# A change to a kernel

A Trainium2 kernel in Tile for eight cores. Each change is traced through the code before it is run; then its result is given, and at the end why.

## The inputs

From the reference program:

~~~python
kernel_name = 'mk_conv_seq_d2_conv_nchw512_f4ee38'
~~~

The reference program's inputs, by name, type and shape, before any split over the cores:

~~~text
x: bfloat16 [8, 512, 32, 32]
L0_conv_gn_weight: bfloat16 [512]
L0_conv_gn_bias: bfloat16 [512]
L0_conv_w_qkv: bfloat16 [1536, 512]
L0_conv_b_qkv: bfloat16 [1536]
L0_conv_w_proj: bfloat16 [512, 512]
L0_conv_b_proj: bfloat16 [512]
L1_conv_gamma: bfloat16 [512]
L1_conv_beta: bfloat16 [512]
L1_conv_q_w: bfloat16 [512, 512]
L1_conv_q_b: bfloat16 [512]
L1_conv_k_w: bfloat16 [512, 512]
L1_conv_k_b: bfloat16 [512]
L1_conv_v_w: bfloat16 [512, 512]
L1_conv_v_b: bfloat16 [512]
L1_conv_p_w: bfloat16 [512, 512]
L1_conv_p_b: bfloat16 [512]
~~~

## The kernel

This version passes the check below.

~~~python
from collections import deque
from contextlib import ExitStack
from concourse import bass, mybir
from concourse.libnrt import PhysicalAddress, logical_to_physical_core_id
from concourse.kernels.custom_comms.operand import get_peer_info
ET = mybir.EngineType
AF = mybir.ActivationFunctionType
OP = mybir.AluOpType
BF = mybir.dt.bfloat16
F32 = mybir.dt.float32
I32 = mybir.dt.int32
T = 1024
C = 512
LIM_LO = 2.0 ** -40
LIM_HI = 2.0 ** 40
def input_shard_spec():
    eight = ("core_a", "core_b", "hbm")
    return {"x": (eight, None, None, None), "L0_conv_w_proj": (eight, None), "L1_conv_k_w": (None, eight), "L1_conv_p_w": (eight, None)}
def make_identity(nc, t):
    nc.gpsimd.memset(t, 1.0)
    nc.gpsimd.affine_select(out=t, in_=t, pattern=[[-1, 128]], compare_op=OP.is_equal, fill=0.0, base=0, channel_multiplier=1)
def make_blocks(nc, t, size, value):
    n = 128 // size
    v = t.rearrange("p (g i) -> p g i", i=size)
    nc.gpsimd.memset(t, value)
    nc.gpsimd.affine_select(out=v, in_=v, pattern=[[-size, n], [0, size]], compare_op=OP.is_ge, fill=0.0, base=0, channel_multiplier=1)
    nc.gpsimd.affine_select(out=v, in_=v, pattern=[[size, n], [0, size]], compare_op=OP.is_ge, fill=0.0, base=size - 1, channel_multiplier=-1)
def kernel(tc, ins, outs):
    nc = tc.nc
    out = outs[0]
    ov = out.rearrange("b (ct p) h w -> p b ct (h w)", p=128)
    x_d = ins["x"].rearrange("b (ct p) h w -> p (b ct) (h w)", p=128)
    CH = 256
    NCH = T // CH
    with ExitStack() as es:
        const = es.enter_context(tc.tile_pool(name="const", bufs=1))
        work = es.enter_context(tc.tile_pool(name="work", bufs=1))
        pp = es.enter_context(tc.tile_pool(name="pp", bufs=2))
        pc = es.enter_context(tc.tile_pool(name="pc", bufs=2))
        small = es.enter_context(tc.tile_pool(name="small", bufs=4))
        psS = es.enter_context(tc.tile_pool(name="psS", bufs=3, space=bass.MemoryType.PSUM))
        psM = es.enter_context(tc.tile_pool(name="psM", bufs=2, space=bass.MemoryType.PSUM))
        es.enter_context(tc.manual_schedule(engines={ET.PE, ET.DVE, ET.Activation}))
        x = work.tile([128, 4, T], BF, name="x")
        for ct in range(4):
            (nc.sync if ct % 2 == 0 else nc.scalar).dma_start(out=x[:, ct], in_=x_d[:, ct])
        bq = ins["L0_conv_b_qkv"].rearrange("(hp h2 three j) -> three hp h2 j", h2=2, three=3, j=64)
        GW, GB, BQ, BP, GAM, BET, QB, VB2, PB, BV = range(10)
        names = {GW: "L0_conv_gn_weight", GB: "L0_conv_gn_bias", BP: "L0_conv_b_proj", GAM: "L1_conv_gamma", BET: "L1_conv_beta",
                 QB: "L1_conv_q_b", VB2: "L1_conv_v_b", PB: "L1_conv_p_b"}
        rows_a = const.tile([12, 128], BF, name="rows_a")
        rows_b = const.tile([28, 128], BF, name="rows_b")
        def load_vec(eng, i):
            dst = rows_a[4 * i:4 * i + 4, :] if i < 3 else rows_b[4 * i - 12:4 * i - 8, :]
            if i in names:
                eng.dma_start(out=dst, in_=ins[names[i]].rearrange("(a b) -> a b", b=128))
            else:
                eng.dma_start(out=dst.rearrange("a (h2 j) -> a h2 j", h2=2), in_=bq[0 if i == BQ else 2])
        load_vec(nc.sync, GW)
        load_vec(nc.sync, GB)
        load_vec(nc.sync, BQ)
        wr = work.tile([128, 4, C], BF, name="wr")
        nc.sync.dma_start(out=wr[:], in_=ins["L0_conv_w_qkv"].rearrange("(h x) c -> x h c", x=192)[0:128, 0:4])
        own = work.tile([128, C], BF, name="own")
        ownp = work.tile([64, C], BF, name="ownp")
        pid = nc.sync.partition_id()
        wown = ins["L0_conv_w_qkv"]
        nc.sync.dma_start(out=own[0:64], in_=wown[bass.ds(pid * 192 + 128, 64), :])
        nc.sync.dma_start(out=own[64:128], in_=wown[bass.ds((pid // 2) * 192 + (pid % 2) * 64 + 768, 64), :])
        nc.sync.dma_start(out=ownp[:], in_=ins["L0_conv_w_proj"][:, :])
        warm = const.tile([128, 512], BF, name="warm")
        nc.vector.memset(warm[:], 0.0)
        warmx = const.tile([128, 1], F32, name="warmx")
        nc.scalar.activation(warmx[:], warm[:, 0:1], AF.Exp)
        ident = const.tile([128, 128], BF, name="ident")
        make_identity(nc, ident[:])
        m16 = const.tile([128, 128], F32, name="m16")
        make_blocks(nc, m16[:], 16, 1.0 / 16)
        mhalf = const.tile([128, 4], F32, name="mhalf")
        nc.gpsimd.memset(mhalf[:], -0.5)
        m64 = const.tile([128, 128], F32, name="m64")
        make_blocks(nc, m64[:], 64, 1.0 / 64 / T)
        ones = const.tile([128, 128], BF, name="ones")
        nc.gpsimd.memset(ones[:], 1.0)
        mine = const.tile([128, 640], BF, name="mine")
        nc.gpsimd.memset(mine[:, 512:640], 0.0)
        vt = [work.tile([128, 8, 65], BF, name=f"vt{i}") for i in range(8)]
        for sb in range(8):
            nc.gpsimd.memset(vt[sb][:, :, 64:65], 1.0)
        def spin(n):
            ps = psS.tile([128, 512], F32, tag="S", name="spin")
            for i in range(n):
                nc.tensor.matmul(ps[:], lhsT=warm[:, 0:128], rhs=warm[:], start=True, stop=True)
        mine_a = work.tile([128, 4, 192], BF, name="mine_a", tag="r_L1_conv_q_w")
        every_a = work.tile([128, 8, 4 * 192], BF, name="every_a")
        ea = every_a[:].rearrange("p r (ct i) -> p r ct i", i=192)
        wT = [work.tile([128, 4, C], BF, name=f"wT{k}") for k in range(2)]
        wpT = work.tile([128, 4, C], BF, name="wpT")
        def flip_w(hp):
            ps = psS.tile([128, 2, 4, 128], BF, tag="S", name="tps")
            for e in range(2):
                for ct in range(4):
                    nc.tensor.transpose(ps[:, e, ct], wr[:, 2 * hp + e, ct * 128:(ct + 1) * 128], ident[:])
            def evac():
                for k in range(2):
                    nc.scalar.copy(wT[k][:, :, hp * 128:hp * 128 + 128].rearrange("p ct (e j) -> p e ct j", e=2), ps[:, :, :, 64 * k:64 * k + 64])
            return evac
        def flip_own():
            ps = psS.tile([128, 4, 192], BF, tag="S", name="ops")
            for ct in range(4):
                nc.tensor.transpose(ps[:, ct, 0:128], own[:, ct * 128:(ct + 1) * 128], ident[:])
                nc.tensor.transpose(ps[:, ct, 128:192], ownp[:, ct * 128:(ct + 1) * 128], ident[:64, :64])
            nc.scalar.copy(mine_a[:], ps[:])
        def gather_a():
            with tc.collective(replica_groups=[list(range(8))], shared_outs=[every_a[:]], sems=1) as cg:
                cg.remote_dma_broadcast_einops(every_a[:], mine_a[:].rearrange("p a b -> p (a b)"), remote_sem=cg.sems[0], repeat="R p f -> S p R f")
                cg.wait_inc(cg.sems[0], 16, acquire=[every_a[:]])
            for k in range(2):
                nc.gpsimd.tensor_copy(wT[k][:, :, 256:512].rearrange("p ct (h i) -> p ct h i", h=4),
                                      ea.rearrange("p (h k) ct i -> p k ct h i", k=2)[:, k, :, :, 64:128])
            nc.gpsimd.tensor_copy(wpT[:].rearrange("p ct (r i) -> p ct r i", r=8), ea[:, :, :, 128:192].rearrange("p r ct i -> p ct r i"))
        def affine(st, w, b):
            g = psM.tile([128, 4, 2], F32, tag="m", name="gps")
            gf = g[:].rearrange("p a b -> p (a b)")
            nc.tensor.matmul(gf, lhsT=m16[:], rhs=st[:].rearrange("p a b -> p (a b)"), start=True, stop=True)
            nc.tensor.transpose(vps[:], rows_a[:], ident[:12, :12])
            var = small.tile([128, 4], F32, name="var")
            gs = small.tile([128, 4, 2], F32, name="gs")
            nc.vector.tensor_copy(gs[:], g[:])
            nc.vector.tensor_tensor(var[:], gs[:, :, 0], gs[:, :, 0], OP.mult)
            nc.vector.tensor_tensor(var[:], gs[:, :, 1], var[:], OP.subtract)
            rs = small.tile([128, 4], F32, name="rs")
            nc.vector.tensor_scalar(var[:], in0=var[:], scalar1=0.0, scalar2=1e-5, op0=OP.max, op1=OP.add)
            nc.gpsimd.tensor_tensor(rs[:], var[:], mhalf[:, 0:4], OP.pow)
            late()
            flip_own()
            spin(4)
            nc.vector.tensor_copy(va[:].rearrange("p a b -> p (a b)"), vps[:])
            a = small.tile([128, 4], F32, name="a_g1")
            d = small.tile([128, 4], F32, name="d_g1")
            mw = small.tile([128, 4], F32, name="mw")
            nc.vector.tensor_tensor(mw[:], gs[:, :, 0], w, OP.mult)
            nc.vector.tensor_tensor(a[:], rs[:], w, OP.mult)
            nc.vector.tensor_tensor(d[:], rs[:], mw[:], OP.mult)
            nc.vector.tensor_tensor(d[:], b, d[:], OP.subtract)
            return a, d
        st1 = const.tile([128, 4, 2], F32, name="st1")
        junk = work.tile([128, T], BF, name="junk")
        va = const.tile([128, 3, 4], F32, name="va")
        vps = psM.tile([128, 12], BF, tag="m", name="vps")
        nc.scalar.activation(junk[:], x[:, 1], AF.Identity, scale=1.0 / T, accum_out=st1[:, 1, 0:1])
        nc.scalar.activation(junk[:], x[:, 1], AF.Square, scale=1.0 / 32, accum_out=st1[:, 1, 1:2])
        half3 = small.tile([128, 2], F32, name="half3")
        nc.scalar.activation(junk[:, 0:512], x[:, 3, 0:512], AF.Identity, scale=1.0 / T, accum_out=half3[:, 0:1])
        nc.scalar.activation(junk[:, 0:512], x[:, 3, 0:512], AF.Square, scale=1.0 / 32, accum_out=half3[:, 1:2])
        bs = {ct: small.tile([128, 2, 6], F32, name=f"bs{ct}") for ct in (0, 2, 3)}
        ag = {ct: small.tile([128, 2], F32, name=f"ag{ct}") for ct in (0, 2, 3)}
        m2 = small.tile([128, 1], F32, name="m2")
        def bn(ct, k):
            nc.vector.bn_stats(bs[ct][:, k], x[:, ct, k * 512:(k + 1) * 512])
        def agg(ct):
            nc.vector.bn_aggr(ag[ct][:], bs[ct][:].rearrange("p a b -> p (a b)"))
        def moments(ct):
            nc.vector.tensor_copy(st1[:, ct, 0:1], ag[ct][:, 0:1])
            nc.vector.scalar_tensor_tensor(st1[:, ct, 1:2], in0=ag[ct][:, 0:1], scalar=ag[ct][:, 0:1], in1=ag[ct][:, 1:2], op0=OP.mult, op1=OP.add)
        bn(0, 0)
        bn(0, 1)
        bn(2, 0)
        agg(0)
        bn(2, 1)
        moments(0)
        nc.vector.bn_stats(bs[3][:, 0], x[:, 3, 512:1024])
        agg(2)
        nc.vector.bn_aggr(ag[3][:], bs[3][:, 0])
        moments(2)
        nc.vector.scalar_tensor_tensor(m2[:], in0=ag[3][:, 0:1], scalar=ag[3][:, 0:1], in1=ag[3][:, 1:2], op0=OP.mult, op1=OP.add)
        nc.vector.scalar_tensor_tensor(st1[:, 3, 0:1], in0=ag[3][:, 0:1], scalar=0.5, in1=half3[:, 0:1], op0=OP.mult, op1=OP.add)
        nc.vector.scalar_tensor_tensor(st1[:, 3, 1:2], in0=m2[:], scalar=0.5, in1=half3[:, 1:2], op0=OP.mult, op1=OP.add)
        spin(12)
        flip_w(0)()
        late = flip_w(1)
        a1, d1 = affine(st1, va[:, GW], va[:, GB])
        gather_a()
        wks = work.tile([128, 4, 64], BF, name="wks")
        wps = work.tile([64, C], BF, name="wps")
        def load_w(name):
            t = work.tile([128, 4, C], BF, name="r_" + name)
            nc.sync.dma_start(out=t[:], in_=ins[name].rearrange("(ot p) c -> p ot c", p=128))
            return t
        for i in (BET, GAM, QB, VB2, BV, BP, PB):
            load_vec(nc.sync, i)
        w_qr = load_w("L1_conv_q_w")
        nc.sync.dma_start(out=wks[:], in_=ins["L1_conv_k_w"].rearrange("(ot p) c -> p ot c", p=128))
        nc.sync.dma_start(out=wps[:], in_=ins["L1_conv_p_w"][:, :])
        w_vr = load_w("L1_conv_v_w")
        h = work.tile([128, 4, T], BF, name="h")
        for th in range(2):
            cols = slice(th * 512, (th + 1) * 512)
            for ct in range(3):
                nc.vector.tensor_scalar(h[:, ct, cols], in0=x[:, ct, cols], scalar1=a1[:, ct:ct + 1], scalar2=d1[:, ct:ct + 1], op0=OP.mult, op1=OP.add)
            nc.scalar.activation(h[:, 3, cols], x[:, 3, cols], AF.Identity, scale=a1[:, 3:4], bias=d1[:, 3:4])
        q = [work.tile([128, T], BF, name=f"q{i}") for i in range(4)]
        k_ = [work.tile([128, T], BF, name=f"k{i}") for i in range(4)]
        aT = work.tile([128, 8, C], BF, name="aT")
        a_ = work.tile([128, 4, T], BF, name="a_")
        rall = const.tile([128, 72], F32, name="rall")
        rl0 = rall[:, 0:64].rearrange("p (a b) -> p a b", b=4)
        rl1 = rall[:, 64:72].rearrange("p (a b) -> p a b", b=2)
        rls = []
        def g_qk(hp, w, th):
            dst = (q if w == 0 else k_)[hp]
            ps = psM.tile([128, 512], F32, tag="m", name="qps")
            for ct in range(4):
                nc.tensor.matmul(ps[:], lhsT=wT[w][:, ct, hp * 128:(hp + 1) * 128], rhs=h[:, ct, th * 512:(th + 1) * 512], start=ct == 0, stop=ct == 3)
                if ct < 3:
                    yield
            if w == 1 and hp == 0:
                nc.scalar.copy(dst[:, th * 512:(th + 1) * 512], ps[:])
            elif w == 1:
                nc.vector.tensor_copy(dst[:, th * 512:(th + 1) * 512], ps[:])
            else:
                nc.vector.tensor_scalar(dst[:, th * 512:(th + 1) * 512], in0=ps[:], scalar1=va[:, BQ, hp:hp + 1], scalar2=None, op0=OP.add)
        def g_v(sb):
            ps = psM.tile([128, 512], F32, tag="m", name="vps2")
            for ct in range(4):
                nc.tensor.matmul(ps[:], lhsT=h[:, ct, sb * 128:(sb + 1) * 128], rhs=ea[:, :, ct, 0:64], start=ct == 0, stop=ct == 3)
                if ct < 3:
                    yield
            nc.vector.tensor_copy(vt[sb][:, :, 0:64], ps[:].rearrange("p (a b) -> p a b", b=64))
        def score(g):
            hp, th, sb = g // 16, g % 16 // 8, g % 8
            if g % 16 == 0:
                P[hp] = pp.tile([128, 2, 8, T], BF, tag="P", name="P")
            S = psS.tile([128, 2, 512], F32, tag="S", name="S")
            for e in range(2):
                nc.tensor.matmul(S[:, e], lhsT=k_[hp][64 * e:64 * e + 64, sb * 128:(sb + 1) * 128],
                                 rhs=q[hp][64 * e:64 * e + 64, th * 512:(th + 1) * 512], start=True, stop=True)
            nc.scalar.activation(P[hp][:, :, sb, th * 512:(th + 1) * 512], S[:], AF.Exp, scale=0.125)
        def g_av(hp, e, half):
            head = 2 * hp + e
            ps = psM.tile([128, 4, 65], F32, tag="m", name="avps")
            for i in range(4):
                tb = half * 4 + i
                for sb in range(8):
                    nc.tensor.matmul(ps[:, i], lhsT=P[hp][:, e, sb, tb * 128:(tb + 1) * 128], rhs=vt[sb][:, head], start=sb == 0, stop=sb == 7)
                if i < 3:
                    yield
            r = rl0[:, 2 * head + half]
            nc.vector.reciprocal(r, ps[:, :, 64])
            nc.vector.tensor_tensor(aT[:, half * 4:half * 4 + 4, head * 64:head * 64 + 64], ps[:, :, 0:64],
                                    r.unsqueeze(2).broadcast_to([128, 4, 64]), OP.mult)
        P = [None] * 4
        qk_half = lambda *a: list(g_qk(*a))
        v_proj = lambda *a: list(g_v(*a))
        attend = lambda *a: list(g_av(*a))
        def flip(hp, half, act=False):
            tp = psM.tile([128, 512], BF, tag="m", name="atp")
            for i in range(4):
                nc.tensor.transpose(tp[:, i * 128:(i + 1) * 128], aT[:, half * 4 + i, hp * 128:(hp + 1) * 128], ident[:])
            (nc.scalar.copy if act else nc.vector.tensor_copy)(a_[:, hp, half * 512:(half + 1) * 512], tp[:])
        every = work.tile([128, 8, 640], BF, name="every")
        M_t = work.tile([128, 4, C], BF, name="M", tag="wr")
        M = [M_t[:, 0:2], M_t[:, 2:4]]
        brow = const.tile([1, 2, C], BF, name="brow")
        vec = const.tile([128, 7, 4], F32, name="vec")
        vecb = const.tile([128, 7, 4], BF, name="vecb")
        raw = const.tile([128, 2, 4, 64], BF, name="raw")
        wpsT = const.tile([128, 4, 64], BF, name="wpsT")
        def vectors():
            ps = psM.tile([128, 28], BF, tag="m", name="vps2")
            nc.tensor.transpose(ps[:], rows_b[:], ident[:28, :28])
            nc.vector.tensor_copy(vec[:].rearrange("p a b -> p (a b)"), ps[:])
            nc.vector.tensor_copy(vecb[:].rearrange("p a b -> p (a b)"), ps[:])
        def col(i):
            return vec[:, i - 3]
        def colb(i, ct):
            return vecb[:, i - 3, ct:ct + 1]
        def flip_p():
            ps = psM.tile([128, 4, 64], BF, tag="m", name="pps")
            for mt in range(4):
                nc.tensor.transpose(ps[:, mt], wps[:, mt * 128:(mt + 1) * 128], ident[:64, :64])
            nc.vector.tensor_copy(wpsT[:], ps[:])
        def g_fold(i, l, r):
            ps = psM.tile([128, 4, 64], F32, tag="m", name="fps")
            for cb in range(4):
                for ot in range(4):
                    nc.tensor.matmul(ps[:, cb], lhsT=l[:, ot, cb * 128:(cb + 1) * 128], rhs=r[:, ot], start=ot == 0, stop=ot == 3)
                if cb % 2 == 0:
                    yield
            nc.vector.tensor_copy(raw[:, i], ps[:])
            nc.vector.tensor_tensor(mine[:, 256 * i:256 * i + 256].rearrange("p (a b) -> p a b", b=64), ps[:],
                                    col(GAM).unsqueeze(2).broadcast_to([128, 4, 64]), OP.mult)
        def fold_bias():
            ps = psM.tile([1, 2, 64], F32, tag="m", name="rps")
            for i, (b, w) in enumerate(((QB, wks), (VB2, wpsT))):
                for ct in range(4):
                    nc.tensor.matmul(ps[:, i], lhsT=colb(b, ct), rhs=w[:, ct], start=ct == 0, stop=False)
                for ct in range(4):
                    nc.tensor.matmul(ps[:, i], lhsT=colb(BET, ct), rhs=raw[:, i, ct], start=False, stop=ct == 3)
            nc.vector.tensor_copy(mine[0:1, 512:640], ps[:].rearrange("p a b -> p (a b)"))
        def gather():
            with tc.collective(replica_groups=[list(range(8))], shared_outs=[every[:]], sems=1) as cg:
                cg.remote_dma_broadcast_einops(every[:], mine[:], remote_sem=cg.sems[0], repeat="R p f -> S p R f")
                cg.wait_inc(cg.sems[0], 16, acquire=[every[:]])
        b0 = const.tile([128, 4], F32, name="b0")
        b1 = const.tile([128, 4], F32, name="b1")
        ub = const.tile([128, 4], F32, name="ub")
        def carried():
            ps = psM.tile([128, 4], F32, tag="m", name="bps")
            for ob in range(4):
                for ct in range(4):
                    nc.tensor.matmul(ps[:, ob:ob + 1], lhsT=wpT[:, ct, ob * 128:(ob + 1) * 128], rhs=colb(BV, ct), start=ct == 0, stop=ct == 3)
            nc.vector.tensor_tensor(b0[:], ps[:], col(BP), OP.add)
        def spread():
            for i in range(2):
                nc.gpsimd.tensor_copy(M[i][:].rearrange("p ct (r i) -> p r ct i", i=64), every[:, :, 128 * i:128 * i + 128].rearrange("p r (ct i) -> p r ct i", i=64))
            nc.gpsimd.tensor_copy(brow[:].rearrange("p b (r i) -> p r b i", i=64), every[0:1, :, 512:640].rearrange("p r (b i) -> p r b i", i=64))
        def gathered_bias():
            ps = psM.tile([128, 2, 4], F32, tag="m", name="gbps")
            for i in range(2):
                for cb in range(4):
                    nc.tensor.matmul(ps[:, i, cb:cb + 1], lhsT=brow[:, i, cb * 128:(cb + 1) * 128], rhs=ones[0:1, 0:1], start=True, stop=True)
            nc.vector.tensor_tensor(ub[:], ps[:, 0], col(GAM), OP.mult)
            nc.vector.tensor_tensor(b1[:], ps[:, 1], col(PB), OP.add)
        for w in range(2):
            qk_half(0, w, 0)
        qk_half(0, 1, 1)
        qk = lambda *a: ("b", lambda: g_qk(*a))
        vp = lambda sb: ("b", lambda: g_v(sb))
        av = lambda *a: ("b", lambda: g_av(*a))
        fd = lambda *a: ("b", lambda: g_fold(*a))
        fl = lambda hp, half: ("s", lambda: flip(hp, half))
        def publish():
            fold_bias()
            gather()
            spread()
        order = deque([
            qk(0, 0, 1), vp(0), vp(1), vp(2), vp(3), vp(4), qk(1, 0, 0), qk(1, 1, 0), vp(5), qk(1, 1, 1), vp(6), vp(7), qk(1, 0, 1),
            av(0, 0, 0), av(0, 1, 0), av(0, 0, 1), fl(0, 0), qk(2, 0, 0), qk(2, 1, 0), av(0, 1, 1),
            qk(2, 1, 1), fl(0, 1), av(1, 0, 0), qk(2, 0, 1), av(1, 1, 0), av(1, 0, 1), fl(1, 0), qk(3, 0, 0), qk(3, 1, 0), av(1, 1, 1), qk(3, 1, 1), fl(1, 1),
            av(2, 0, 0), ("s", vectors), qk(3, 0, 1), av(2, 1, 0), ("s", flip_p), av(2, 0, 1), fd(0, w_qr, wks), fl(2, 0), av(2, 1, 1), fd(1, w_vr, wpsT), fl(2, 1),
            av(3, 0, 0), ("s", publish), av(3, 1, 0), ("s", carried)])
        now = None
        def step():
            nonlocal now
            while now is None:
                if not order:
                    return False
                kind, f = order.popleft()
                if kind == "s":
                    smalls.append(f)
                else:
                    now = f()
            if next(now, 0) is None:
                return True
            now = None
            return True
        smalls = deque()
        quota, spent = 0.0, 0
        share = 2.45
        for g0 in range(0, 64, 3):
            for g in range(g0, min(g0 + 3, 64)):
                score(g)
                quota += share
            while spent < quota and step():
                spent += 1
            if smalls:
                smalls.popleft()()
                quota -= 1
        while step() or smalls:
            while smalls:
                smalls.popleft()()
        x1 = work.tile([128, 4, T], BF, name="x1")
        xb = work.tile([128, 4, T], BF, name="xb", tag="x")
        h2 = work.tile([128, 4, T], BF, name="h2", tag="h")
        u = work.tile([128, 4, T], BF, name="u", tag="aT")
        sAB = const.tile([128, 4, 2, 2], F32, name="sAB")
        pr = {}
        added = {(1, 1), (2, 1), (3, 1)}
        def proj(ob, th, cts, addx=False):
            if (ob, th) not in pr:
                if (ob, th) == (1, 1):
                    pr[ob, th] = psM.tile([128, 512], F32, tag="m", name="pps")[:]
                elif th:
                    pr[ob, th] = psS.tile([128, 512], F32, tag="S", name="pps")[:]
                else:
                    both = psS.tile([128, 2, 512], F32, tag="S", name="pps")
                    pr[ob, th], pr[ob + 1, th] = both[:, 0], both[:, 1]
            cols = slice(th * 512, (th + 1) * 512)
            if addx:
                nc.tensor.matmul(pr[ob, th], lhsT=ident[:], rhs=x[:, ob, cols], start=True, stop=False)
            for ct in cts:
                nc.tensor.matmul(pr[ob, th], lhsT=wpT[:, ct, ob * 128:(ob + 1) * 128], rhs=a_[:, ct, cols], start=ct == 0 and (ob, th) not in added, stop=ct == 3)
        def finish0(ob, th, mode=0):
            cols = slice(th * 512, (th + 1) * 512)
            sa, sb = sAB[:, ob, th, 0:1], sAB[:, ob, th, 1:2]
            if mode == 2:
                nc.scalar.activation(x1[:, ob, cols], pr[ob, th], AF.Identity, bias=b0[:, ob:ob + 1], accum_out=sa)
                nc.scalar.activation(junk[:, cols], pr[ob, th], AF.Square, bias=b0[:, ob:ob + 1], accum_out=sb)
                return
            nc.vector.scalar_tensor_tensor(x1[:, ob, cols], in0=pr[ob, th], scalar=b0[:, ob:ob + 1], in1=x[:, ob, cols], op0=OP.add, op1=OP.add, accum_out=sa)
            if mode == 1:
                nc.vector.scalar_tensor_tensor(junk[:, 0:512], in0=x1[:, ob, cols], scalar=1.0, in1=x1[:, ob, cols], op0=OP.mult, op1=OP.mult, accum_out=sb)
            else:
                nc.scalar.activation(junk[:, cols], x1[:, ob, cols], AF.Square, accum_out=sb)
        rs2 = {}
        def stats2(o):
            g = psM.tile([128, 2, 2], F32, tag="m", name="gps2")
            for th in range(2):
                nc.tensor.matmul(g[:], lhsT=m64[:], rhs=sAB[:, o:o + 2, th], start=th == 0, stop=th == 1)
            gs = small.tile([128, 2, 2], F32, name="gs2")
            nc.vector.tensor_copy(gs[:], g[:])
            var = small.tile([128, 2], F32, name="var2")
            nc.vector.tensor_tensor(var[:], gs[:, :, 0], gs[:, :, 0], OP.mult)
            nc.vector.tensor_tensor(var[:], gs[:, :, 1], var[:], OP.subtract)
            rs = small.tile([128, 2], F32, name="rs2")
            nc.vector.tensor_scalar(var[:], in0=var[:], scalar1=0.0, scalar2=1e-5, op0=OP.max, op1=OP.add)
            nc.gpsimd.tensor_tensor(rs[:], var[:], mhalf[:, 0:2], OP.pow)
            for i in range(2):
                rs2[o + i] = gs[:, i, 0:1], rs[:, i:i + 1]
        def apply2(ob):
            m, rs = rs2[ob]
            for th in range(2):
                cols = slice(th * 512, (th + 1) * 512)
                nc.vector.tensor_scalar(h2[:, ob, cols], in0=x1[:, ob, cols], scalar1=m, scalar2=rs, op0=OP.subtract, op1=OP.mult)
        for ob in range(2):
            proj(ob, 0, (0, 1, 2))
        flip(3, 0)
        attend(3, 0, 1)
        proj(0, 0, (3,))
        proj(1, 0, (3,))
        finish0(0, 0)
        finish0(1, 0)
        attend(3, 1, 1)
        proj(2, 0, (0, 1, 2, 3))
        proj(3, 0, (0, 1, 2, 3))
        flip(3, 1, act=True)
        finish0(2, 0)
        finish0(3, 0)
        proj(1, 1, (0, 1, 2), addx=True)
        proj(0, 1, (0, 1, 2))
        proj(1, 1, (3,))
        proj(0, 1, (3,))
        finish0(0, 1, 1)
        finish0(1, 1, 2)
        proj(2, 1, (0, 1, 2, 3), addx=True)
        stats2(0)
        finish0(2, 1, 2)
        proj(3, 1, (0, 1, 2, 3), addx=True)
        finish0(3, 1, 2)
        gathered_bias()
        spin(2)
        apply2(0)
        apply2(1)
        ut = {}
        def u_part(cb, th, cts):
            if (cb, th) not in ut:
                if cb < 3:
                    if (cb, 0) not in ut:
                        both = psS.tile([128, T], F32, tag="S", name="ups")
                        ut[cb, 0], ut[cb, 1] = both[:, 0:512], both[:, 512:1024]
                else:
                    ut[cb, th] = psM.tile([128, 512], F32, tag="m", name="ups2")[:]
            for ct in cts:
                nc.tensor.matmul(ut[cb, th], lhsT=M[ct // 2][:, ct % 2, cb * 128:(cb + 1) * 128], rhs=h2[:, ct, th * 512:(th + 1) * 512], start=ct == 0, stop=ct == 3)
        def u_all(cbs, cts):
            for cb in cbs:
                for th in range(2):
                    u_part(cb, th, cts)
        def u_out(cb, th, eng):
            cols = slice(th * 512, (th + 1) * 512)
            if eng == 0:
                nc.scalar.activation(u[:, cb, cols], ut[cb, th], AF.Identity, bias=ub[:, cb:cb + 1], scale=col(GAM)[:, cb:cb + 1])
            else:
                nc.vector.tensor_scalar(u[:, cb, cols], in0=ut[cb, th], scalar1=col(GAM)[:, cb:cb + 1], scalar2=ub[:, cb:cb + 1], op0=OP.mult, op1=OP.add)
        u_all((0, 1, 2), (0,))
        stats2(2)
        u_all((0, 1, 2), (1,))
        apply2(2)
        u_all((3,), (0, 1))
        apply2(3)
        u_all((0, 1, 2, 3), (2,))
        for cb in (3, 0, 1, 2):
            for th in range(2):
                u_part(cb, th, (3,))
            for th in range(2):
                u_out(cb, th, th)
        vn = [work.tile([128, C], BF, name=f"vn{i}", tag=f"vt{i}") for i in range(8)]
        def vn_proj(sb):
            ps = psM.tile([128, 512], F32, tag="m", name="nps")
            for ct in range(4):
                nc.tensor.matmul(ps[:], lhsT=h2[:, ct, sb * 128:(sb + 1) * 128], rhs=every[:, :, 256 + ct * 64:320 + ct * 64], start=ct == 0, stop=ct == 3)
            if sb % 2:
                nc.vector.tensor_copy(vn[sb][:], ps[:])
            else:
                nc.scalar.copy(vn[sb][:], ps[:])
        scale2 = float(C) ** -0.5
        grp = T // CH
        def scores1(ci, Pc, sg):
            S = psS.tile([128, grp, CH], F32, tag="S", name="S1")
            for i in range(grp):
                sb = sg * grp + i
                for ct in range(4):
                    nc.tensor.matmul(S[:, i], lhsT=h2[:, ct, sb * 128:(sb + 1) * 128], rhs=u[:, ct, ci * CH:(ci + 1) * CH], start=ct == 0, stop=ct == 3)
            nc.scalar.activation(Pc[:, sg * grp:(sg + 1) * grp], S[:], AF.Exp, scale=scale2)
        recv = [pp.tile([128, NCH // 2, 8, 4, CH], BF, tag="P", name="recv") for _ in range(2)]
        flag = const.tile([1, 8], I32, name="flag")
        flags = const.tile([1, 8, 8], I32, name="flags")
        nc.gpsimd.memset(flag[:], 0)
        ccs = ExitStack()
        cc = ccs.enter_context(tc.collective(replica_groups=[list(range(8))], shared_outs=[r[:] for r in recv] + [flags[:]], sems=2 * NCH + 4))
        ys = [work.tile([128, 4, CH], BF, name=f"y{ci}", tag=f"q{ci}") for ci in range(NCH)]
        def send(ci):
            cols = slice(ci * CH, (ci + 1) * CH)
            rv = recv[ci // 2][:, ci % 2]
            y = ys[ci]
            last = ci + 1 == NCH
            groups = [(ob, ob + 1) for ob in range(4)] if last else [(0, 2), (2, 3), (3, 4)] if ci + 2 == NCH else [(0, 2), (2, 4)]
            s0 = 2 * ci + last
            for arm in tc.SwitchCoreId([ET.Pool, ET.SP], n=128):
                rank = arm.logical % 8
                PA = lambda l: PhysicalAddress.from_phys(logical_to_physical_core_id(l, arm.node_id_4), node_id=arm.node_id_4)
                dst = PA(arm.logical - rank)
                if rank:
                    p = get_peer_info(arm.pa, dst)
                    for i, (o0, o1) in enumerate(groups):
                        cc.remote_dma(rv[:, rank, o0:o1], y[:, o0:o1], remote_sem=cc.sems[s0 + i], pid=p.peer_pid, routing_id=p.peer_routing_id, dma_engine_mask=p.peer_dma_mask)
                else:
                    if ci == 0:
                        cc.wait_entry_barrier(synchronizes=[])
                    tot = sum(get_peer_info(PA(arm.logical + j), dst).peer_dma_mask.bit_count() for j in range(1, 8))
                    for i, (o0, o1) in enumerate(groups):
                        if not last or i == 0:
                            for a, b in groups if last else [(o0, o1)]:
                                nc.sync.dma_start(out=ov[:, 0, a:b, cols], in_=y[:, a:b])
                        cc.wait_inc(cc.sems[s0 + i], tot, acquire=[rv[:, :, o0:o1]])
                        for ob in range(o0, o1):
                            nc.sync.dma_start(out=ov[:, 1:8, ob, cols], in_=rv[:, 1:8, ob])
        def rowsum1(Pc):
            lp = psS.tile([128, 2], F32, tag="S", name="lps")
            for i in range(2):
                for sb in range(8):
                    nc.tensor.matmul(lp[:, i:i + 1], lhsT=Pc[:, sb, i * 128:(i + 1) * 128], rhs=ones[:, 0:1], start=sb == 0, stop=sb == 7)
            r = rl1[:, len(rls)]
            rls.append(r)
            nc.vector.reciprocal(r, lp[:])
            dg = small.tile([128, 2, 128], BF, name="dg", bufs=2)
            for i in range(2):
                nc.vector.tensor_scalar(dg[:, i], in0=ident[:], scalar1=r[:, i:i + 1], scalar2=None, op0=OP.mult)
            return dg
        def spread1(dg):
            ps = psS.tile([128, CH], F32, tag="S", name="rbps")
            nc.tensor.matmul(ps[:], lhsT=ones[:], rhs=dg[:].rearrange("p a b -> p (a b)"), start=True, stop=True)
            rl = small.tile([128, CH], F32, name="rl", bufs=2)
            nc.scalar.copy(rl[:], ps[:])
            return rl
        def raise_flag():
            hi = small.tile([128, 1], F32, name="hi")
            nc.vector.tensor_reduce(hi[:], rall[:], axis=mybir.AxisListType.X, op=OP.max)
            lo = small.tile([128, 1], F32, name="lo")
            nc.vector.tensor_reduce(lo[:], rall[:], axis=mybir.AxisListType.X, op=OP.min)
            ok = small.tile([128, 1], F32, name="ok")
            nc.vector.tensor_scalar(ok[:], in0=lo[:], scalar1=LIM_LO, scalar2=None, op0=OP.is_ge)
            nc.vector.scalar_tensor_tensor(ok[:], in0=hi[:], scalar=LIM_HI, in1=ok[:], op0=OP.is_le, op1=OP.mult)
            bad = small.tile([128, 1], BF, name="bad")
            nc.vector.tensor_scalar(bad[:], in0=ok[:], scalar1=-1.0, scalar2=1.0, op0=OP.mult, op1=OP.add)
            return bad
        def send_flag(bad):
            ps = psS.tile([1, 1], F32, tag="S", name="badps")
            nc.tensor.matmul(ps[:], lhsT=bad[:], rhs=ones[:, 0:1], start=True, stop=True)
            nc.vector.tensor_copy(flag[:, 0:1], ps[:])
        def attend1(ci, Pc, rl, ob, mid=None):
            ps = psM.tile([128, CH], F32, tag="m", name="ops")
            for sb in range(8):
                nc.tensor.matmul(ps[:], lhsT=vn[sb][:, ob * 128:(ob + 1) * 128], rhs=Pc[:, sb], start=sb == 0, stop=sb == 7)
            if mid is not None:
                rl = spread1(mid)
            tmp = small.tile([128, CH], BF, name="tmp")
            nc.vector.tensor_tensor(tmp[:], ps[:], rl[:], OP.mult)
            nc.vector.tensor_tensor(ys[ci][:, ob], tmp[:], xb[:, ob, ci * CH:(ci + 1) * CH], OP.add)
            return rl
        Pc = [pc.tile([128, 8, CH], BF, tag="Pc", name="Pc")]
        for sb in range(4):
            vn_proj(sb)
        scores1(0, Pc[0], 0)
        scores1(0, Pc[0], 1)
        vn_proj(4)
        vn_proj(5)
        dg = rowsum1(Pc[0])
        vn_proj(6)
        vn_proj(7)
        rl = spread1(dg)
        for ob in range(4):
            nc.vector.tensor_scalar(xb[:, ob], in0=x1[:, ob], scalar1=b1[:, ob:ob + 1], scalar2=None, op0=OP.add)
        for ci in range(NCH):
            more = ci + 1 < NCH
            if more:
                Pc.append(pc.tile([128, 8, CH], BF, tag="Pc", name="Pc"))
                if ci + 2 < NCH:
                    scores1(ci + 1, Pc[ci + 1], 0)
            rl = attend1(ci, Pc[ci], rl, 0, None if more else dg)
            attend1(ci, Pc[ci], rl, 1)
            if ci + 2 == NCH:
                scores1(ci + 1, Pc[ci + 1], 0)
            if not more:
                send_flag(bad)
            if more and ci + 2 < NCH:
                scores1(ci + 1, Pc[ci + 1], 1)
            attend1(ci, Pc[ci], rl, 2)
            if ci + 2 == NCH:
                scores1(ci + 1, Pc[ci + 1], 1)
            elif more:
                dg = rowsum1(Pc[ci + 1])
            attend1(ci, Pc[ci], rl, 3)
            if ci + 2 == NCH:
                dg = rowsum1(Pc[ci + 1])
            elif more:
                rl = spread1(dg)
            if ci + 2 == NCH:
                bad = raise_flag()
            send(ci)
        cc.remote_dma_broadcast_einops(flags[:], flag[:], remote_sem=cc.sems[2 * NCH + 3], repeat="R p f -> S p R f")
        cc.wait_inc(cc.sems[2 * NCH + 3], 16, acquire=[flags[:]])
        ccs.close()
        anybad = const.tile([1, 1], I32, name="anybad")
        nc.vector.tensor_reduce(anybad[:], flags[:].rearrange("p a b -> p (a b)"), axis=mybir.AxisListType.X, op=OP.max)
        def softmax_rows(S, scale):
            Sf = S[:].rearrange("p a b -> p (a b)")
            nm = small.tile([128, 1], F32, name="nm")
            nc.vector.tensor_reduce(nm[:], Sf, axis=mybir.AxisListType.X, op=OP.max)
            nc.vector.tensor_scalar(nm[:], in0=nm[:], scalar1=-scale, scalar2=None, op0=OP.mult)
            Pn = pc.tile([128, 8, 128], BF, tag="Pc", name="Pn")
            l = small.tile([128, 1], F32, name="lrow")
            nc.scalar.activation(Pn[:].rearrange("p a b -> p (a b)"), Sf, AF.Exp, scale=scale, bias=nm[:], accum_out=l[:])
            nc.vector.reciprocal(l[:], l[:])
            nc.vector.tensor_scalar(Pn[:], in0=Pn[:], scalar1=l[:], scalar2=None, op0=OP.mult)
            tp = psM.tile([128, 8, 128], BF, tag="m", name="ptp")
            for sb in range(8):
                nc.tensor.transpose(tp[:, sb], Pn[:, sb], ident[:])
            PT = pc.tile([128, 8, 128], BF, tag="Pc", name="PT")
            nc.vector.tensor_copy(PT[:], tp[:])
            return PT
        v = nc.values_load(anybad[0:1, 0:1], min_val=0, max_val=128)
        with tc.If(v > 0):
            x = work.tile([128, 4, T], BF, name="x", tag="x")
            h = work.tile([128, 4, T], BF, name="h", tag="h")
            for ct in range(4):
                nc.sync.dma_start(out=x[:, ct], in_=x_d[:, ct])
                nc.vector.tensor_scalar(h[:, ct], in0=x[:, ct], scalar1=a1[:, ct:ct + 1], scalar2=d1[:, ct:ct + 1], op0=OP.mult, op1=OP.add)
            q = [work.tile([128, T], BF, name=f"q{i}", tag=f"q{i}") for i in range(4)]
            k_ = [work.tile([128, T], BF, name=f"k{i}", tag=f"k{i}") for i in range(4)]
            vt = [work.tile([128, 8, 65], BF, name=f"vt{i}", tag=f"vt{i}") for i in range(8)]
            aT = work.tile([128, 8, C], BF, name="aT", tag="aT")
            for hp in range(4):
                for w in range(2):
                    for th in range(2):
                        qk_half(hp, w, th)
            for sb in range(8):
                v_proj(sb)
            for hp in range(4):
                for tb in range(8):
                    for e in range(2):
                        S = psS.tile([128, 2, 512], F32, tag="S", name="Sf")
                        for th in range(2):
                            nc.tensor.matmul(S[:, th], lhsT=q[hp][64 * e:64 * e + 64, tb * 128:(tb + 1) * 128],
                                             rhs=k_[hp][64 * e:64 * e + 64, th * 512:(th + 1) * 512], start=True, stop=True)
                        PT = softmax_rows(S, 0.125)
                        ps = psM.tile([128, 64], F32, tag="m", name="afps")
                        head = 2 * hp + e
                        for sb in range(8):
                            nc.tensor.matmul(ps[:], lhsT=PT[:, sb], rhs=vt[sb][:, head, 0:64], start=sb == 0, stop=sb == 7)
                        nc.vector.tensor_copy(aT[:, tb, head * 64:head * 64 + 64], ps[:])
                for half in range(2):
                    flip(hp, half)
            pr.clear()
            added.clear()
            for th in range(2):
                for ob in range(4):
                    proj(ob, th, (0, 1, 2, 3))
                    finish0(ob, th)
            h2 = work.tile([128, 4, T], BF, name="h2", tag="h")
            u = work.tile([128, 4, T], BF, name="u", tag="aT")
            xb = work.tile([128, 4, T], BF, name="xb", tag="x")
            vn = [work.tile([128, C], BF, name=f"vn{i}", tag=f"vt{i}") for i in range(8)]
            for o in (0, 2):
                stats2(o)
                for ob in (o, o + 1):
                    apply2(ob)
                    nc.vector.tensor_scalar(xb[:, ob], in0=x1[:, ob], scalar1=b1[:, ob:ob + 1], scalar2=None, op0=OP.add)
            ut.clear()
            for cb in range(4):
                for th in range(2):
                    u_part(cb, th, (0, 1, 2, 3))
                for th in range(2):
                    u_out(cb, th, th)
            for sb in range(8):
                vn_proj(sb)
            yf = [work.tile([128, 4, 512], BF, name=f"yf{half}", tag=("r_L1_conv_q_w", "r_L1_conv_v_w")[half]) for half in range(2)]
            for tb in range(8):
                S = psS.tile([128, 2, 512], F32, tag="S", name="Sf")
                for th in range(2):
                    for ct in range(4):
                        nc.tensor.matmul(S[:, th], lhsT=u[:, ct, tb * 128:(tb + 1) * 128], rhs=h2[:, ct, th * 512:(th + 1) * 512], start=ct == 0, stop=ct == 3)
                PT = softmax_rows(S, scale2)
                for ob in range(4):
                    ps = psM.tile([128, 128], F32, tag="m", name="ofps")
                    for sb in range(8):
                        nc.tensor.matmul(ps[:], lhsT=vn[sb][:, ob * 128:(ob + 1) * 128], rhs=PT[:, sb], start=sb == 0, stop=sb == 7)
                    nc.vector.tensor_tensor(yf[tb // 4][:, ob, tb % 4 * 128:tb % 4 * 128 + 128], ps[:], xb[:, ob, tb * 128:(tb + 1) * 128], OP.add)
            rf = [pp.tile([128, 8, 4, 512], BF, tag="P", name="rf") for _ in range(2)]
            with tc.collective(replica_groups=[list(range(8))], shared_outs=[r[:] for r in rf], sems=2) as cf:
                for half in range(2):
                    cf.remote_dma_broadcast_einops(rf[half][:].rearrange("p r a b -> p r (a b)"), yf[half][:].rearrange("p a b -> p (a b)"),
                                                   remote_sem=cf.sems[half], repeat="R p f -> S p R f")
                for half in range(2):
                    cf.wait_inc(cf.sems[half], 16, acquire=[rf[half][:]])
            for half in range(2):
                for ob in range(4):
                    nc.sync.dma_start(out=ov[:, :, ob, half * 512:(half + 1) * 512], in_=rf[half][:, :, ob])
~~~

## The check

Each version is built for the chip and then run in the instruction-level simulator with its race detector on. The run must end, and the outputs must be finite and agree with the reference within bounds. A version can fail by a data race, a semaphore race, a deadlock, NaN or inf, wrong values, a read of memory that it has not written, or a refusal by the build. The simulator fills memory that was never written with NaN and refuses most reads of bytes that still belong to an earlier tile. Tile gives a tile its slot at its first write; tiles of one tag take their slots in the order in which the code first writes them, while other ready work may be reordered; a deadlock over slots is found when the kernel is built.

## Change 1, to the kernel above

~~~diff
--- before.py
+++ after.py
@@ -340,33 +340,32 @@
             qk(2, 1, 1), fl(0, 1), av(1, 0, 0), qk(2, 0, 1), av(1, 1, 0), av(1, 0, 1), fl(1, 0), qk(3, 0, 0), qk(3, 1, 0), av(1, 1, 1), qk(3, 1, 1), fl(1, 1),
             av(2, 0, 0), ("s", vectors), qk(3, 0, 1), av(2, 1, 0), ("s", flip_p), av(2, 0, 1), fd(0, w_qr, wks), fl(2, 0), av(2, 1, 1), fd(1, w_vr, wpsT), fl(2, 1),
             av(3, 0, 0), ("s", publish), av(3, 1, 0), ("s", carried)])
-        now = None
+        smalls, state = deque(), dict(now=None, done=0, fresh=True)
         def step():
-            nonlocal now
-            while now is None:
+            while state["now"] is None:
                 if not order:
                     return False
                 kind, f = order.popleft()
                 if kind == "s":
                     smalls.append(f)
                 else:
-                    now = f()
-            if next(now, 0) is None:
-                return True
-            now = None
+                    state.update(now=f(), done=0)
+            if next(state["now"], 0) is None:
+                state["done"] += 1
+            else:
+                state.update(now=None, fresh=False)
             return True
-        smalls = deque()
         quota, spent = 0.0, 0
-        share = 2.45
+        total = 4 * sum(kind == "b" for kind, _ in order)
         for g0 in range(0, 64, 3):
             for g in range(g0, min(g0 + 3, 64)):
                 score(g)
-                quota += share
+                quota += 80 / 30 if g < 30 else (total - 82) / 34
+            state["fresh"] = True
             while spent < quota and step():
                 spent += 1
-            if smalls:
-                smalls.popleft()()
-                quota -= 1
+                if smalls and state["now"] is not None and (state["done"] == 3 or state["fresh"] and state["done"] <= 2):
+                    smalls.popleft()()
         while step() or smalls:
             while smalls:
                 smalls.popleft()()
~~~

### Trace

1. The hunk, part by part.
 - `now` and `nonlocal` become `state` with `now`, `done` and `fresh`. `smalls` is created earlier.
 - `step()` counts yields in `done` and clears `fresh` when a block ends.
 - `share = 2.45` becomes `80 / 30` per score for g < 30, then `(total - 82) / 34`.
 - The pop of one small per group of three scores becomes a pop inside the step loop, without the `quota -= 1`.
 - Affected: the traced order of the PE and DVE streams; PSUM tags `m` (2 slots) and `S` (3 slots); `pp` tag `P` (2 slots); and the write-before-read order of `q`, `k_`, `vt`, `aT`, `a_`, `vec`, `wpsT`, `raw` and `mine`.

2. `step()` itself. `next(state["now"], 0)` gives None at a bare `yield` and 0 at exhaustion, so `done` counts yields. `g_qk`, `g_v` and `g_av` yield three times (4 steps). `g_fold` yields at cb 0 and 2 (3 steps). `done` is reset by `state.update(now=f(), done=0)`. `state` is mutated and never rebound, so dropping `nonlocal` is legal.

3. Totals. The "b" entries number 13 + 6 + 9 + 7 + 2 = 37, so `total` = 148. Real steps are 148 - 2 = 146. The quota is 30 * 80/30 = 80, then 34 * 66/34 = 66, for a sum of 146. The constant 82 is 80 plus the two missing fold steps, so the counts agree. A rounding error shifts at most one step in a group.

4. Cumulative step at which each block ends:
 - qk(0,0,1) 4; vp 0-4 by 24; qk(1,0,0) 28; qk(1,1,0) 32; vp5 36; qk(1,1,1) 40; vp6 44; vp7 48; qk(1,0,1) 52.
 - av(0,0,0) 56; av(0,1,0) 60; av(0,0,1) 64; qk(2,0,0) 68; qk(2,1,0) 72; av(0,1,1) 76; qk(2,1,1) 80.
 - av(1,0,0) 84; qk(2,0,1) 88; av(1,1,0) 92; av(1,0,1) 96; qk(3,0,0) 100; qk(3,1,0) 104; av(1,1,1) 108; qk(3,1,1) 112.
 - av(2,0,0) 116; qk(3,0,1) 120; av(2,1,0) 124; av(2,0,1) 128; fd0 131; av(2,1,1) 135; fd1 138; av(3,0,0) 142; av(3,1,0) 146.

 Steps spent after n scores: 3→8, 6→16, 9→24, 15→40, 18→48, 21→56, 24→64, 27→72, 30→80, 33→86, 36→92, 39→98, 42→104, 45→110, 48→115, 51→121, 54→127, 57→133, 60→139, 63→145, 64→146.

5. Is any `q` or `k_` read by `score` before it is traced?
 - Score 8 needs q0 th1 (step 4), and its group begins at 16.
 - Score 16, in the group that begins at 40, needs steps 28 and 32. Score 20 needs 40 and has 48. Score 24 needs 52 and has 64.
 - Score 32 needs 68 and 72 and has 80. Score 36 needs 80 and has 92. Score 40 needs 88 and has 98.
 - Score 48 needs 100 and 104 and has 115. Score 52 needs 112 and has 121.
 - Score 56, in the group of 54, needs 120 and has 127 - 6 = 121. This is the tightest margin, one step. The quota before that group is 80 + 24 * 66/34 = 126.6 only after n = 54. The group that contains scores 54-56 starts after n = 54, so it in fact has 127. The margin is seven steps, and the subtraction above was wrong.

6. Does any `g_av` read P too early? av(0,0,0) runs in steps 53-56, after score 20, and needs P[0] th0 (scores 0-7) and all `vt` (step 48). av(0,0,1) needs scores up to 15. av(1,0,0) starts at 81, after score 32, and needs 16-23. av(1,0,1) starts at 93, after score 38, and needs up to 31. av(2,0,0) starts at 113, after score 47, and needs 32-39. av(2,0,1) starts at 125, with 53 scores traced, and needs up to 47. av(3,0,0) starts at 139 and needs 48-55, while 59 has been traced. Every producer comes first.

7. Can the two `P` slots lock? P[2] is first written by the exp of score 32, traced after step 80. The last reader of P[0] is av(0,1,1), which ends at 76. P[3] is written at score 48, after step 115, and P[1]'s last reader ends at 108. Each release depends only on work traced earlier, so no cycle forms.

8. Is a small delayed past its consumer? A pop needs `done == 3`, or `fresh` with `done <= 2`. Every four-step block reaches `done == 3` while `now` is set, and each small stands in front of a four-step block, never directly before a fold.
 - fl(1,1) is queued at 113 and popped at 115.
 - `vectors` is queued at 117 and popped at 119. It writes `vec` before fd0's `col(GAM)` at 131.
 - `flip_p` is queued at 125 and popped at 127. It writes `wpsT` before fd1 starts at 136.
 - fl(2,0) is queued at 132 and popped at 134.
 - fl(2,1) is queued at 139 and popped at 140, with `fresh` set.
 - `publish` is queued at 143 and popped at 145. `raw`, both parts of `mine`, `vecb` and `wpsT` are all written by 138.
 - The earlier flips go the same way: fl(0,0) is queued at 65, after aT heads 0 and 1 half 0 (steps 56 and 60).

 No backlog builds, since each block with `done == 3` pops one and at most one is queued per block.

9. `carried` stands after the last block. The tail's `while step() or smalls` moves it to `smalls`, gets False, and then runs it because `smalls` is non-empty. If rounding makes the last main-loop `step()` return False, the small is still left for the tail. `b0` is thus written before `finish0`. `a_` rows 0-2 are written before `proj(ob, 0, (0, 1, 2))`.

10. PSUM with a small inside an open block. The open block holds one `m` slot and the small needs the other. That slot's previous tile has its evacuation traced earlier, at the end of its block or small. `flip`, `vectors`, `flip_p` and `fold_bias` each use one `m` tile and evacuate it in the same call. The open block's next matmul is behind the small's transposes on PE and waits on nothing the small withholds, so there is no cycle.

11. Can a small's start flag disturb the open accumulation? The Trainium skill's PSUM page says that `first_mm` clears bits over one 2 KiB bank and the quadrants written. Tile pads each PSUM tile to a bank, so the small's tile is in another bank. `avps` groups run one `i` at a time and yield only after `stop`. `qps` yields mid-group, but only other banks are touched meanwhile. Its bits survive.

12. `publish` amid av(3,1,0). `gather` sends `mine` after fold_bias's DVE copy. `spread` writes `M` over tag `wr`, whose readers, the `flip_w` transposes, ended long before. `every` has no earlier reader. The semaphore and count of 16 are unaltered.

13. Weighing. The riskiest new access is `vec` or `wpsT` in the folds, since smalls no longer pop once per score group. The `state["done"] == 3` test closes it, at steps 119 and 127. The P slot reuse at score 32 is closed by step 76 against 80. Nothing found fails, so the forecast is a pass.

Verdict before the run: it passes the check (chance of passing: 93 in 100).

### Result

The version passed the check.

## Why change 1 passed

A near version read memory that it had not written, or went out of bounds:

~~~text
concourse.bass_interp.WorkerFailure: Worker process crashed during simulation: 1 (exit code 1), 2 (exit code 1), 3 (exit code 1), 4 (exit code 1), 5 (exit code 1), 6 (exit code 1), 7 (exit code 1), 8 (exit code 1)
Worker 1 raised RuntimeError: Attempt to read data for sbuf tensor k2_316 (id: 61) accessed memory that's uninitialized
(The other workers' errors are in this exception's `raised`, and on stderr.)
~~~

From that version to this one:

~~~diff
--- before.py
+++ after.py
@@ -357,9 +357,9 @@
             return True
         quota, spent = 0.0, 0
-        share = (4 * sum(kind == "b" for kind, _ in order) - 2) / 64
+        total = 4 * sum(kind == "b" for kind, _ in order)
         for g0 in range(0, 64, 3):
             for g in range(g0, min(g0 + 3, 64)):
                 score(g)
-                quota += share
+                quota += 80 / 30 if g < 30 else (total - 82) / 34
             state["fresh"] = True
             while spent < quota and step():
~~~

The code's own rule decides this case: `score(g)` must be traced after the block that writes the `q` and `k_` halves it reads. The pacing can most easily break this at score 32, the first to read `k_[2]` and `q[2]`. Their first halves are written when `qk(2, 0, 0)` and `qk(2, 1, 0)` end, at steps 68 and 72.

The near version spread the steps evenly: (4·37 − 2)/64 = 2.28125 per score. After 30 scores its quota is 68.4375, so 69 steps are spent. The group of scores 30 to 32 then starts with `q[2]` half written and `k_[2]` not written at all. That fits the message, which names `k2_316` as uninitialized. The message does not name the reader, which is likely the matmul of score 32.

In this version `80 / 30 if g < 30` brings 80 steps before that group, eight past step 72. The later rate, 66/34, still meets every need. The smallest later margin is at score 56, which needs step 120 and has 127. The old constant, 2.45, gives 73.5, so up to 74 steps, less one for each small popped. How near that came to 72 was not needed here.

On a chip. No chip run of this version is shown, and a pass in the simulator leaves that open.

The trace in hindsight. Step 5 decided it: "Score 32 needs 68 and 72 and has 80" is the very place where the near version broke. Step 6 miscounts: "with 53 scores traced". Steps 125 to 127 come after the group that ends at score 53, so 54 scores are traced; the conclusion stands. Step 5's "one step" margin was already corrected there to seven. Step 8's "each small stands in front of a four-step block" is not true of `carried`, which ends the list; step 9 handles it correctly. Step 13 ranks `vec`, `wpsT` and the P slots as riskiest, while the near run shows that it was `k_[2]`, which step 5 had closed. The pass settles the doubt about PSUM slots at the build, and the one about late smalls in the simulator. No step rested on left-out lines.

To carry over. When a change repaces interleaved work by a quota, tabulate the steps spent before each score group against the step that ends each producer block, first where a new head pair begins. A matching total does not show that each producer comes in time.
